# A change to a kernel

A Trainium2 kernel in raw Bass. Each change is traced through the code before it is run; then its result is given, and at the end why.

## The inputs

From the reference program:

~~~python
kernel_name = 'mk_conv_preact_d4_conv_nchw512_r4_a10635'
~~~

The reference program's inputs, by name, type and shape:

~~~text
x: float32 [4, 128, 16, 16]
L0_conv_Wq: float32 [128, 128]
L0_conv_bq: float32 [128]
L0_conv_Wk: float32 [128, 128]
L0_conv_bk: float32 [128]
L0_conv_Wv: float32 [128, 128]
L0_conv_bv: float32 [128]
L0_conv_Wo: float32 [128, 128]
L0_conv_bo: float32 [128]
L1_conv_conv_w: float32 [128, 8, 3, 3]
L1_conv_bn1_gamma: float32 [128]
L1_conv_bn1_beta: float32 [128]
L1_conv_bn2_gamma: float32 [128]
L1_conv_bn2_beta: float32 [128]
L1_conv_prelu_a: float32 [128]
L2_conv_dw_w: float32 [128, 1, 3, 3]
L2_conv_dw_b: float32 [128]
L2_conv_bn1_g: float32 [128]
L2_conv_bn1_b: float32 [128]
L2_conv_bn1_m: float32 [128]
L2_conv_bn1_v: float32 [128]
L2_conv_pw_w: float32 [128, 128, 1, 1]
L2_conv_pw_b: float32 [128]
L2_conv_bn2_g: float32 [128]
L2_conv_bn2_b: float32 [128]
L2_conv_bn2_m: float32 [128]
L2_conv_bn2_v: float32 [128]
L3_conv_w_qkv: float32 [384, 128]
L3_conv_w_out: float32 [128, 128]
L3_conv_b_out: float32 [128]
~~~

## The kernel

This version passes the check below. Parts that the changes do not touch are left out, as marked.

~~~python
import concourse.bass as bass
from concourse import mybir
from contextlib import ExitStack
B, C, H, W = 4, 128, 16, 16
N = H * W
HALF = N // 2
TAPS = 9
PH, PW = H + 2, W + 2
GN_GROUP = C // 32
CONV_GROUP = C // 16
HEAD = 16
CONV_FAN = CONV_GROUP * TAPS
EPS = 1e-5
PAIRS, HALFC = B // 2, C // 2
TILE = 32
# ... lines 16 to 23 left out
def columns(fields):
    at, out = 0, {}
    for name, width in fields:
        out[name] = slice(at, at + width)
        at += width
    return out, at
def build(nc, x, early, late, out):
# ... lines 31 to 35 left out
    LC, LATE_W = columns(LATE)
    x_v = x.rearrange("b c h w -> b c (h w)")
    out_v = out.rearrange("b c h w -> b c (h w)")
    ctx = ExitStack()
    with ctx:
        def sb(name, shape, dt=fp32):
            return ctx.enter_context(nc.sbuf_tensor(name, shape, dt))
        def sem(name):
            return ctx.enter_context(nc.semaphore(name))
# ... lines 45 to 91 left out
        xs = [sb(f"x{i}", [C, B, N] if i != 2 else [C, B, PH, PW]) for i in range(5)]
        x2_inside = xs[2][:, :, 1:H + 1, 1:W + 1]
# ... lines 94 to 125 left out
        pw_scaled = sb("pw_scaled", [C, 2 * PAIRS, C])
        l2_diag = sb("l2_scale_diag", [C, C])
        limit2 = sb("prune2_limit", [C, 1])
        amax = sb("amax", [C, B])
        floor = sb("floor", [C, B])
        x3_sum = sb("x3_sum", [C, B])
        mean_floor = sb("gn3_mean_floor", [C, B])
        out_bias = sb("out_bias", [C, B])
        q3 = sb("q3", [C, B, N])
        nmax3 = sb("nmax3", [C, B])
        e3 = sb("e3", [C, B, N])
        sum3 = sb("sum3", [C, B])
        rinv3 = sb("rinv3", [C, B])
        vt3 = sb("vt3", [C, B, 2, C])
        kt3 = sb("kt3", [C, B, 2, C])
        ctxT = sb("ctxT", [C, B, C])
        proj = sb("proj", [C, B, C])
        st = sb("gn_stats", [C, 4, B, 6])
        mv = sb("gn_mean_sq", [C, 4, B, 3])
        msq0 = sb("gn_mean_squared", [C, B])
        squares = sb("squares", [C, 2, B, N])
        gs = sb("gn_group", [C, 4, B, 2])
        ve = sb("gn_var_eps", [C, 4, B])
        rstd = sb("gn_rstd", [C, 4, B])
        x1_sum = sb("x1_half_sum", [C, B, 2])
        bn1_m = sb("bn1_mean", [C, B])
        bn1_msq = sb("bn1_squared_mean", [C, B])
        bn1_v = sb("bn1_channel_var", [C, B])
        bn1_dev = sb("bn1_deviation", [C, B])
        bn1_dev_sq = sb("bn1_deviation_sq", [C, B])
        bn1_sq = sb("bn1_mean_sq", [C, B])
        bn1_inv = sb("bn1_inv_var", [C, B])
        bn1_tmp = sb("bn1_products", [C, 2, B])
        bn1_e2 = sb("bn1_e2", [C, 2])
        bn_mv = sb("bn_mean_var", [C, 2, 2])
        bn_ve = sb("bn_var_eps", [C, 2])
        bn_rs = sb("bn_rstd", [C, 2])
        bn_scale = sb("bn_scale", [C, 2])
        bn_shift = sb("bn_shift", [C, 2])
        bn2_st = sb("bn2_stats", [C, B, 6])
        banks = [ctx.enter_context(nc.psum_tensor(f"bank{i}", [C, 512], fp32)) for i in range(8)]
        q_ps, k_ps = banks[0][:, 0:N], banks[1][:, 0:N]
        v_ps = banks[2][:, 0:N]
        s_ps = [banks[3], banks[4]]
        pt_ps = banks[5]
        o_ps = [banks[i][:, 0:N] for i in (6, 0, 6, 1)]
        setup_ps = banks[6]
        warm_ps = banks[4]
        conv_ps = [banks[i][:, 0:N] for i in (0, 1, 2, 5)]
        dw_ps = [[banks[i][:, 0:N] for i in pair] for pair in ((3, 4), (0, 1))]
        pw_ps = [banks[i][:, 0:N] for i in (6, 2, 3, 4)]
        linear_ps = [banks[3][:, 0:N], banks[4][:, 0:N]]
        late_warm_ps = banks[6]
        gap_warm_ps = banks[5]
        l2_row_ps = banks[4][:, N:N + C]
        k3_ps = [banks[(6, 2)[b % 2]][:, 0:N] for b in range(B)]
        vt_ps = banks[5][:, 0:N]
        kt_ps = banks[1][:, 0:N]
        pj_ps = [banks[i][:, 0:C] for i in (4, 4, 4, 5)]
        y_ps = [banks[i][:, 0:N] for i in (6, 2, 1, 3)]
        gn_ps = banks[7]
        cx_ps = [banks[(3, 7)[b % 2]][:, 0:C] for b in range(B)]
        x_in = [sem("x_in0"), sem("x_in1")]
        early_in = sem("early_in")
        late_in = sem("late_in")
        halves_in = sem("halves_in")
        stored = sem("stored")
        pool_step = sem("pool_step")
        dve_step = sem("dve_step")
        warm_ready = sem("warm_ready")
        gn_consts = sem("gn_consts")
        pool_consts = sem("pool_consts")
        sum_masks = sem("sum_masks")
        head_mask_ready = sem("head_mask_ready")
        conv_w_ready = sem("conv_w_ready")
        dw_diag_ready = sem("dw_diag_ready")
        tap_sum_ready, valid_ready = sem("tap_sum_ready"), sem("valid_ready")
        l2_consts = sem("l2_consts")
        borders = sem("borders")
        conv_sign_ready = sem("conv_sign_ready")
        setup_mm = sem("setup_mm")
        setup_done = sem("setup_done")
        sw_var_ready = sem("sw_var_ready")
        sw_rstd_ready = sem("sw_rstd_ready")
        stats_ready = [sem(f"stats_ready{i}") for i in range(4)]
        group_ready = [sem(f"group_ready{i}") for i in range(4)]
        group_read = [sem(f"group_read{i}") for i in range(4)]
        var_ready = [sem(f"var_ready{i}") for i in range(4)]
        rstd_ready = [sem(f"rstd_ready{i}") for i in range(4)]
        t_ready = [sem(f"t_ready{i}") for i in range(4)]
        q_mm, k_mm, v_mm = sem("q_mm"), sem("k_mm"), sem("v_mm")
        q_ready, k_ready, v_ready = sem("q_ready"), sem("k_ready"), sem("v_ready")
        s_mm = sem("s_mm")
        nmax_ready = sem("nmax_ready")
        exp_ready = sem("exp_ready")
        pt_mm, pt_ready = sem("pt_mm"), sem("pt_ready")
        o_mm = sem("o_mm")
        xb_ready = sem("xb_ready")
        v_late_ready = sem("v_late_ready")
        x1_square_ready, x1_sum_ready = sem("x1_square_ready"), sem("x1_sum_ready")
        x1_ready = sem("x1_ready")
        bn_var_ready, bn_rstd_ready = sem("bn_var_ready"), sem("bn_rstd_ready")
        bn_shift_ready = sem("bn_shift_ready")
        sign_ready = sem("sign_ready")
        conv_mm = sem("conv_mm")
        bn2_st_ready = sem("bn2_st_ready")
        h1_ready = sem("h1_ready")
        h1_neg_ready = sem("h1_neg_ready")
        bn2_mean_ready, bn2_scale_ready = sem("bn2_mean_ready"), sem("bn2_scale_ready")
        bn2_gm_ready, sw_gamma_ready = sem("bn2_gm_ready"), sem("sw_gamma_ready")
        conv_neg_ready, minus_x1_res_ready = sem("conv_neg_ready"), sem("minus_x1_res_ready")
        bn2_diag_ready, linear_mm = sem("bn2_diag_ready"), sem("linear_mm")
        x1_h1_ready = sem("x1_h1_ready")
        x2_ready = sem("x2_ready")
        dw_mm = sem("dw_mm")
        mean_diag_ready = sem("mean_diag_ready")
        dw_scale_ready = sem("dw_scale_ready")
        l2_diag_ready, l2_row_mm, pw_scaled_ready = sem("l2_diag_ready"), sem("l2_row_mm"), sem("pw_scaled_ready")
        h2_ready = sem("h2_ready")
        h2_max_ready = sem("h2_max_ready")
        pwT_ready = sem("pwT_ready")
        pw_mm = sem("pw_mm")
        floor_ready = sem("floor_ready")
        x3_ready = sem("x3_ready")
        x3_sum_ready = sem("x3_sum_ready")
        mean_floor_ready = sem("mean_floor_ready")
        ident_tile_ready, group_swap_ready = sem("ident_tile_ready"), sem("group_swap_ready")
        out_bias_ready = sem("out_bias_ready")
        k3_mm, q3_mm, vt3_mm = sem("k3_mm"), sem("q3_mm"), sem("vt3_mm")
        nmax3_ready, rinv3_ready = sem("nmax3_ready"), sem("rinv3_ready")
        e3_ready, vt3_ready = sem("e3_ready"), sem("vt3_ready")
        kt3_mm, kt3_ready = sem("kt3_mm"), sem("kt3_ready")
        cx_mm, cx_ready = sem("cx_mm"), sem("cx_ready")
        pj_mm, pj_ready = sem("pj_mm"), sem("pj_ready")
        y3_mm = sem("y3_mm")
        t3_ready = [sem(f"t3_ready{b}") for b in range(B)]
        q3_done = [sem(f"q3_done{b}") for b in range(B)]
        x4_ready = sem("x4_ready")
        SCALE = float(C) ** -0.5
        block = ctx.enter_context(nc.Block())
        @block.sync
        def _(sp):
            sp.dma_start(xs[0][:, 0, :], x_v[0]).then_inc(x_in[0], 16)
            sp.dma_start(xs[0][:, 1:B, :], x_v[1:B].rearrange("b c n -> c b n")).then_inc(x_in[1], 16)
            sp.dma_start(ep[:, :], early).then_inc(early_in, 16)
            sp.dma_start(lp[:, :], late).then_inc(late_in, 16)
            first = LC["l2_bias"].start
            for c in range(2):
                half = slice(c * HALFC, (c + 1) * HALFC)
                sp.dma_start(pw2[half, 0:2, :],
                             late[:, LC["pwT"]].rearrange("(r p) o -> p r o", r=2)).then_inc(halves_in, 16)
                sp.dma_start(l2p[half, 0:2, :],
                             late[:, first:first + 9].rearrange("(r p) f -> p r f", r=2)
                             ).then_inc(halves_in, 16)
            sp.dma_start(l2p[:, 2, :], late[:, first + 1:first + 10]).then_inc(halves_in, 16)
            pw_swap = late[:, LC["pwT"]].rearrange("(r s p) o -> s p r o", r=2, s=2)
            l2_swap = late[:, first:first + 9].rearrange("(r s p) f -> s p r f", r=2, s=2)
            for quarter in range(TILES):
                to = slice(quarter * TILE, (quarter + 1) * TILE)
# ... lines 285 to 294 stand in the diff
            def step(ins):
                steps[0] += 1
                ins.then_inc(pool_step, 1)
                pool.wait_ge(pool_step, steps[0])
            def same_block(tile, size):
                inner = [[0, size]] if tile.shape[1] == C else []
                step(nc.gpsimd.affine_select(out=tile[:, :], in_=tile[:, :], compare_op=ALU.is_ge,
                                             fill=0.0, base=0, pattern=[[-size, C // size]] + inner,
                                             channel_multiplier=1))
                return nc.gpsimd.affine_select(out=tile[:, :], in_=tile[:, :], compare_op=ALU.is_ge,
                                               fill=0.0, base=size - 1,
                                               pattern=[[size, C // size]] + inner,
                                               channel_multiplier=-1)
            nc.gpsimd.memset(warm[:, :], 1.0).then_inc(warm_ready, 1)
            nc.gpsimd.memset(ones[:, :], 1.0)
            step(nc.gpsimd.memset(eps_row[:, :], 0.0))
            nc.gpsimd.memset(eps_row[:, 1:4:2], EPS)
            nc.gpsimd.memset(minus_half[:, :], -0.5)
            nc.gpsimd.memset(minus_one[:, :], -1.0)
            nc.gpsimd.memset(plus_half[:, :], 0.5)
            step(nc.gpsimd.memset(group_avg[:, :], 1.0 / GN_GROUP))
            same_block(group_avg, GN_GROUP).then_inc(gn_consts, 1)
            step(nc.gpsimd.memset(ident[:, :], 0.0))
            nc.gpsimd.affine_select(out=ident[:, :], in_=ident[:, :], compare_op=ALU.not_equal,
                                    fill=1.0, base=0, pattern=[[-1, C]],
                                    channel_multiplier=1).then_inc(pool_consts, 1)
            def root(out_ap, in_ap):
                n = in_ap.shape[1]
                return nc.gpsimd.tensor_tensor(out_ap, in_ap, minus_half[:, 0:n], ALU.pow)
            pool.wait_ge(var_ready[0], 1)
            root(rstd[:, 0, 0:1], ve[:, 0, 0:1]).then_inc(rstd_ready[0], 1)
            pool.wait_ge(early_in, 16)
            for i, name in enumerate(("bv", "bo")):
                ins = nc.gpsimd.tensor_scalar(bias_rows[:, i, :], ones[:, :], ep[:, EC[name]], 0.0,
                                              ALU.mult, ALU.add)
            ins.then_inc(pool_consts, 1)
            def other_roots():
                pool.wait_ge(var_ready[0], 2)
                root(rstd[:, 0, 1:B], ve[:, 0, 1:B]).then_inc(rstd_ready[0], 1)
            def x_bias(b):
                pool.wait_ge(setup_done, 2)
                pool.wait_ge(x_in[min(b, 1)], 16)
                nc.gpsimd.tensor_tensor(xb[:, b, :].rearrange("p (a c) -> p a c", a=2),
                                        xs[0][:, b, :].rearrange("p (a c) -> p a c", a=2),
                                        v_bias.unsqueeze(1).to_broadcast([C, 2, C]),
                                        ALU.add).then_inc(xb_ready, 1)
            def conv_masks():
                step(nc.gpsimd.memset(conv_mask[:, :], 1.0))
                step(same_block(conv_mask, CONV_GROUP))
            def conv_weights(taps):
                pool.wait_ge(conv_sign_ready, 1)
                groups = C // CONV_GROUP
                for tap in taps:
                    ins = nc.gpsimd.tensor_tensor(
                        conv_w[:, tap, :].rearrange("p (g o) -> p g o", o=CONV_GROUP),
                        conv_sign[:, tap, :].unsqueeze(1).to_broadcast([C, groups, CONV_GROUP]),
                        conv_mask[:, :].unsqueeze(2).to_broadcast([C, groups, CONV_GROUP]), ALU.mult)
                ins.then_inc(conv_w_ready, 1)
            def x1_sums(b):
                pool.wait_ge(x1_ready, 2 * b + 2)
                nc.gpsimd.tensor_tensor(mv[:, 1, b, 0:1], x1_sum[:, b, 0:1], x1_sum[:, b, 1:2],
                                        ALU.add).then_inc(x1_sum_ready, 1)
# ... lines 357 to 359 left out
            def l2_constants():
                pool.wait_ge(halves_in, 16 * 13)
                bias, gain, beta, mean, var = (l2p[:, :, i] for i in range(0, 10, 2))
                step(nc.gpsimd.tensor_scalar(l2_ve[:, :], var, 1.0, EPS, ALU.mult, ALU.add))
# ... lines 364 to 367 left out
                step(nc.gpsimd.tensor_tensor(l2_shift[:, :], l2_t2[:, :], beta, ALU.add))
                nc.gpsimd.tensor_scalar(limit1[:, 0:2], l2_shift[:, 0:2], -1.0, DW_THRESH,
                                        ALU.mult, ALU.add)
                nc.gpsimd.tensor_scalar(limit1[:, 2:4], l2_shift[:, 3:5], -1.0, DW_THRESH,
                                        ALU.mult, ALU.add)
                nc.gpsimd.tensor_scalar(limit2[:, :], l2_shift[:, 2:3], -1.0, PW_THRESH,
                                        ALU.mult, ALU.add).then_inc(l2_consts, 1)
            def sum_mask():
                nc.gpsimd.tensor_scalar(group_sum[:, :], group_avg[:, :], 1.0 / N, 0.0,
                                        ALU.mult, ALU.add).then_inc(sum_masks, 1)
            def tap_sums():
# ... lines 379 to 381 left out
                nc.gpsimd.tensor_tensor(rows[:, 0, :], taps[:, 1, :], taps[:, 2, :], ALU.add)
                step(nc.gpsimd.tensor_tensor(rows[:, 2, :], taps[:, 0, :], taps[:, 1, :], ALU.add))
                step(nc.gpsimd.tensor_tensor(rows[:, 1, :], rows[:, 2, :], taps[:, 2, :], ALU.add))
                nc.gpsimd.tensor_tensor(sums[:, :, 0], rows[:, :, 1], rows[:, :, 2], ALU.add)
                step(nc.gpsimd.tensor_tensor(sums[:, :, 2], rows[:, :, 0], rows[:, :, 1], ALU.add))
                nc.gpsimd.tensor_tensor(sums[:, :, 1], sums[:, :, 2], rows[:, :, 2],
                                        ALU.add).then_inc(tap_sum_ready, 1)
            def group_swaps():
                there = group_swap[:, :].rearrange("p (h s o) -> p s h o", h=2, s=2)
                here = group_avg[:, :].rearrange("p (h s o) -> p s h o", h=2, s=2)
                for side in range(2):
                    ins = nc.gpsimd.tensor_scalar(there[:, side], here[:, 1 - side], 1.0 / N, 0.0,
                                                  ALU.mult, ALU.add)
# ... lines 395 to 416 left out
            def x3_sum_less_floor(b):
                pool.wait_ge(x3_ready, b + 1)
                nc.gpsimd.tensor_scalar(mv[:, 3, b, 0:1], floor[:, b:b + 1], -float(N),
                                        x3_sum[:, b:b + 1], ALU.mult,
                                        ALU.add).then_inc(x3_sum_ready, 1)
            def mean_with_floor(b):
                pool.wait_ge(group_read[3], b + 1)
                nc.gpsimd.tensor_tensor(mean_floor[:, b:b + 1], gs[:, 3, b, 0:1], floor[:, b:b + 1],
                                        ALU.add).then_inc(mean_floor_ready, 1)
            def norm3_second(b):
                pool.wait_ge(mean_floor_ready, b + 1)
                pool.wait_ge(rstd_ready[3], b + 1)
                nc.gpsimd.tensor_scalar(t3[:, b, :], xs[3][:, b, :], mean_floor[:, b:b + 1],
# ... lines 430 to 435 left out
            def out_bias_less_floor(b):
                pool.wait_ge(floor_ready, b + 1)
                nc.gpsimd.tensor_tensor(out_bias[:, b:b + 1], lp[:, LC["b_out"]], floor[:, b:b + 1],
# ... lines 439 to 497 left out
        def _(act):
# ... lines 499 to 508 left out
            def dw_diagonal(tap):
                if tap == 0:
                    act.wait_ge(ident_tile_ready, 1)
                at = LC["dw"].start + tap
                nc.scalar.activation(dw_diag[:, tap, :], ident_tile[:, :], ACT.Copy,
                                     scale=lp[:, at:at + 1]).then_inc(dw_diag_ready, 1)
            def valid_sum_out():
                act.wait_ge(tap_sum_ready, 1)
                image = valid_sum[:, :].rearrange("p (h w) -> p h w", h=H)
                edge, inside = slice(0, H, H - 1), slice(1, H - 1)
# ... lines 519 to 538 left out
            def x1_square(b):
                act.wait_ge(x1_ready, 2 * b + 2)
                nc.scalar.activation(squares[:, 0, b, :], xs[1][:, b, :], ACT.Square,
# ... lines 542 to 580 left out
            def square_sum3(b):
                act.wait_ge(x3_ready, b + 1)
                nc.scalar.activation(squares[:, 1, b, :], xs[3][:, b, :], ACT.Square,
# ... lines 584 to 601 left out
            def q3_out(b):
                act.wait_ge(q3_mm, b + 1)
                nc.scalar.activation(q3[:, b, :], q_ps, ACT.Copy).then_inc(q3_done[b], 1)
# ... lines 605 to 612 left out
            def project_out(b):
                act.wait_ge(pj_mm, b + 1)
                act.wait_ge(rinv3_ready, b + 1)
                nc.scalar.activation(proj[:, b, :], pj_ps[b], ACT.Copy,
# ... lines 617 to 690 left out
        def _(dve):
# ... lines 692 to 703 left out
            step(nc.vector.memset(xs[2][:, :, :, :].rearrange("p b h w -> p (b h w)"), 0.0), "x2_border")
            def tile_consts():
                dve.wait_ge(pool_consts, 1)
                nc.vector.tensor_reduce(ident_tile[:, :],
                                        ident[:, :].rearrange("p (g o) -> p o g", g=TILES),
                                        X_AXIS, ALU.add).then_inc(ident_tile_ready, 1)
            def gn_stats(layer, b):
                step(nc.vector.bn_stats(st[:, layer, b, :], xs[layer][:, b, :]), "stats", layer, b)
# ... lines 712 to 714 left out
            def gn_mean_sq(layer, b):
                settle("aggr", layer, b)
                nc.vector.scalar_tensor_tensor(
                    out=mv[:, layer, b, 2:3], in0=mv[:, layer, b, 0:1], scalar=mv[:, layer, b, 0:1],
                    in1=mv[:, layer, b, 1:2], op0=ALU.mult, op1=ALU.add).then_inc(stats_ready[layer], 1)
            def group_out(layer, b):
                dve.wait_ge(group_ready[layer], b + 1)
                nc.vector.tensor_tensor(gs[:, layer, b, :], gn_ps[:, 0:2], eps_row[:, 0:2],
                                        ALU.add).then_inc(group_read[layer], 1)
# ... lines 724 to 729 left out
            def normalise(layer, b, dst, roots_done):
# ... lines 731 to 734 left out
                nc.vector.tensor_scalar(dst, xs[layer][:, b, :], mean, rstd[:, layer, b:b + 1],
# ... lines 736 to 756 left out
            nc.vector.tensor_tensor(mv[:, 0, 1:B, 2], mv[:, 0, 1:B, 1], msq0[:, 1:B],
                                    ALU.add).then_inc(stats_ready[0], 1)
            def other_group_vars():
                dve.wait_ge(group_ready[0], 2)
                nc.vector.tensor_tensor(
                    gs[:, 0, 1:B, :], gn_ps[:, 0:2 * (B - 1)].rearrange("p (b f) -> p b f", f=2),
                    eps_row[:, 0:2].unsqueeze(1).to_broadcast([C, B - 1, 2]),
                    ALU.add).then_inc(group_read[0], 1)
# ... lines 765 to 771 left out
            def sw_stats():
                dve.wait_ge(late_in, 16)
                step(nc.vector.bn_stats(sw_st[:, :], w_out), "sw_st")
                step(nc.vector.tensor_scalar(one_minus_a[:, :], lp[:, LC["prelu"]], -1.0, 1.0,
                                             ALU.mult, ALU.add), "one_minus_a")
# ... lines 777 to 785 left out
            def sw_abs_sum():
                settle("sw_dev")
                step(nc.vector.tensor_reduce(sw_abs[:, :], sw_dev[:, :], X_AXIS, ALU.add,
# ... lines 789 to 803 left out
            def k_out(b):
                dve.wait_ge(k_mm, b + 1)
                nc.vector.tensor_scalar(k[:, b, :], k_ps, ep[:, EC["bk"]], None,
                                        ALU.add).then_inc(k_ready, 1)
# ... lines 808 to 815 left out
            def x1_out(b):
# ... lines 817 to 819 left out
                for par in range(2):
                    side = slice(par * HALF, (par + 1) * HALF)
                    nc.vector.scalar_tensor_tensor(
                        out=xs[1][:, b, side], in0=o_ps[b][:, side], scalar=rinv[:, b, par:par + 1],
                        in1=xb[:, b, side], op0=ALU.mult, op1=ALU.add,
# ... lines 825 to 844 left out
            def bn1_mean_sq():
# ... lines 846 to 855 left out
                step(nc.vector.tensor_tensor(bn1_sq[:, :], bn1_dev_sq[:, :], bn1_v[:, :], ALU.add),
# ... lines 857 to 861 left out
            def bn1_mean():
                settle("bn1_e2")
                step(nc.vector.tensor_scalar(bn1_e2[:, 1:2], bn1_e2[:, 0:1], EPS, None, ALU.add),
# ... lines 865 to 908 left out
            def bn2_var():
                dve.wait_ge(bn2_mean_ready, 1)
                settle("sw_sq")
                nc.vector.tensor_scalar(bn_ve[:, 1:2], bn_mv[:, 1, 1:2], sw_sq[:, :], EPS,
                                        ALU.mult, ALU.add).then_inc(bn_var_ready, 1)
            def linear_parts():
                dve.wait_ge(t_ready[1], 2)
                step(nc.vector.tensor_scalar(res_beta[:, :, :], res[:, 0:2, :], lp[:, LC["bn2_beta"]],
                                             None, ALU.add), "res_beta")
                settle("res_beta")
                nc.vector.scalar_tensor_tensor(
                    out=minus_x1_res[:, :, :], in0=xs[1][:, 0:2, :], scalar=-1.0,
# ... lines 921 to 928 left out
            def h1_out(b):
                dve.wait_ge(bn2_scale_ready, 1)
                nc.vector.scalar_tensor_tensor(
                    out=h1[:, b, :], in0=conv_ps[b], scalar=bn_scale[:, 1:2], in1=res[:, b, :],
                    op0=ALU.mult, op1=ALU.add).then_inc(h1_ready, 1)
            def x1_h1_out(b):
                dve.wait_ge(bn_shift_ready, 2)
                dve.wait_ge(h1_ready, b + 1)
                nc.vector.scalar_tensor_tensor(
                    out=x1_h1[:, b, :], in0=h1[:, b, :], scalar=bn_shift[:, 1:2],
                    in1=xs[1][:, b, :], op0=ALU.subtract, op1=ALU.add).then_inc(x1_h1_ready, 1)
# ... lines 940 to 948 left out
            def x2_out(b):
                dve.wait_ge(h1_neg_ready, b + 1)
                dve.wait_ge(x1_h1_ready, b - 1)
                nc.vector.scalar_tensor_tensor(
                    out=x2_inside[:, b], in0=square(h1_neg[:, b, :]), scalar=one_minus_a[:, :],
                    in1=square(x1_h1[:, b, :]), op0=ALU.mult, op1=ALU.add,
                    accum_out=mv[:, 2, b, 0:1]).then_inc(x2_ready, 1)
            def means2(p):
                dve.wait_ge(group_ready[2], p + 1)
                nc.vector.tensor_tensor(gs2[:, p, :], gn_ps[:, 0:6], eps_row[:, :],
                                        ALU.add).then_inc(group_read[2], 1)
            def pw_scale():
                dve.wait_ge(l2_row_mm, 1)
                dve.wait_ge(halves_in, 16 * 13)
                nc.vector.tensor_tensor(pw_scaled[:, :, :], pw2[:, :, :],
                                        l2_row_ps.unsqueeze(1).to_broadcast([C, 2 * PAIRS, C]),
                                        ALU.mult).then_inc(pw_scaled_ready, 1)
            def prune1_max(p, r):
                dve.wait_ge(dw_mm, 2 * p + r + 1)
                dve.wait_ge(dw_scale_ready, p + 1)
                if r == 0:
                    dve.wait_ge(h2_ready, 2 * p + 1)
                nc.vector.tensor_scalar(h2_linear[:, p, r, :], dw_ps[p][r], dw_scale[:, p, r:r + 1], None,
                                        ALU.mult, ALU.max,
                                        accum_out=amax1[:, p, r:r + 1]).then_inc(h2_max_ready, 1)
            def prune1_weights(p, r):
                dve.wait_ge(h2_max_ready, 2 * p + (1 if r == 1 else 2))
                if p == 0 and r == 1:
                    dve.wait_ge(pw_scaled_ready, 1)
                nc.vector.scalar_tensor_tensor(
                    out=pw_kept[:, p, r, :], in0=amax1[:, p, r:r + 1].to_broadcast([C, C]),
                    scalar=limit1[:, 2 * p + r:2 * p + r + 1], in1=pw_scaled[:, 2 * p + r, :], op0=ALU.is_ge,
                    op1=ALU.mult).then_inc(pwT_ready, 1)
            def prune2_max(b):
                dve.wait_ge(pw_mm, b + 1)
                step(nc.vector.tensor_reduce(amax[:, b:b + 1], pw_ps[b], X_AXIS, ALU.max),
                     "amax", b)
            def prune2_floor(b):
                settle("amax", b)
                nc.vector.scalar_tensor_tensor(
                    out=floor[:, b:b + 1], in0=amax[:, b:b + 1], scalar=limit2[:, :],
                    in1=l2_shift[:, 2:3], op0=ALU.is_lt,
                    op1=ALU.subtract).then_inc(floor_ready, 1)
            def x3_out(b):
                dve.wait_ge(floor_ready, b + 1)
                nc.vector.scalar_tensor_tensor(
                    out=square(xs[3][:, b, :]), in0=square(pw_ps[b]), scalar=floor[:, b:b + 1],
                    in1=x2_inside[:, b], op0=ALU.max, op1=ALU.add,
                    accum_out=x3_sum[:, b:b + 1]).then_inc(x3_ready, 1)
            def norm3(b):
                normalise(3, b, t3[:, b, :], b + 1)
            def q3_out(b):
                dve.wait_ge(q3_mm, b + 1)
                nc.vector.tensor_copy(q3[:, b, :], q_ps).then_inc(q3_done[b], 1)
            def k3_max(b):
                dve.wait_ge(k3_mm, b + 1)
                nc.vector.tensor_reduce(nmax3[:, b:b + 1], k3_ps[b], X_AXIS, ALU.max,
                                        negate=True).then_inc(nmax3_ready, 1)
            def context_out(b):
                dve.wait_ge(cx_mm, b + 1)
                if b == 0:
                    dve.wait_ge(head_mask_ready, 1)
# ... lines 1011 to 1021 stand in the diff
            other_group_vars()
            sw_variance()
            sw_abs_sum()
            norm0(1)
            norm0(2)
            row_max(0)
            k_out(1)
            norm0(3)
            rinv_out(0)
            row_max(1)
            k_out(2)
            sw_scale()
            sw_products()
            k_out(3)
            row_max(2)
            rinv_out(1)
            x1_out(0)
            rinv_out(2)
            row_max(3)
            v_late_out(2)
            rinv_out(3)
            x1_out(1)
            v_late_out(3)
            group_out(1, 0)
            group_var(1, 0)
            x1_out(2)
            group_out(1, 1)
            norm1(0)
            group_var(1, 1)
            x1_out(3)
            group_out(1, 2)
            norm1(1)
            group_var(1, 2)
            x1_channel_mean()
            x1_channel_var()
            group_out(1, 3)
            group_var(1, 3)
            bn1_mean_sq()
            bn1_mean()
            bn1_var()
            bn1_gamma_mean()
            norm1(2)
            norm1(3)
            bn1_threshold()
            linear_parts()
            pw_scale()
            bn2_stats(0)
            bn2_stats(1)
            bn2_stats(2)
            bn2_stats(3)
            bn2_aggr()
            bn2_var()
            bn2_gamma_mean()
            h1_minus_out(0)
            h1_minus_out(1)
            bn2_scale()
            bn2_minus_shift()
            x2_first_out(0)
            x2_first_out(1)
            h1_out(2)
            h1_out(3)
            x1_h1_out(2)
            x1_h1_out(3)
            x2_out(2)
            x2_out(3)
            means2(0)
            prune1_max(0, 1)
            prune1_weights(0, 1)
            prune1_max(0, 0)
            prune1_weights(0, 0)
            means2(1)
            prune2_max(0)
            prune2_floor(0)
            prune2_max(1)
            x3_out(0)
            prune2_floor(1)
            x3_out(1)
            group_out(3, 0)
            group_var(3, 0)
            norm3(0)
            prune1_max(1, 1)
            group_out(3, 1)
            prune1_weights(1, 1)
            group_var(3, 1)
            prune1_max(1, 0)
            prune1_weights(1, 0)
# ... lines 1108 to 1115 stand in the diff
            group_out(3, 2)
            group_var(3, 2)
            group_out(3, 3)
# ... lines 1119 to 1128 stand in the diff
            context_out(3)
            q3_out(3)
            x4_out(1)
            x4_out(2)
            x4_out(3)
        @block.tensor
        def _(pe):
            def keep_warm(count, bank=warm_ps):
                for _ in range(count):
                    nc.tensor.matmul(bank[:, 0:N], warm[:, 0:C], warm[:, :],
                                     start=True, stop=True)
            last_in_bank7 = []
            def take_bank7(read, count):
                if last_in_bank7:
                    pe.wait_ge(*last_in_bank7.pop())
                last_in_bank7.append((read, count))
            def group_means(layer, b):
                if layer == 0:
                    pe.wait_ge(stats_ready[0], 1)
                else:
                    pe.wait_ge(sum_masks, 1)
                    pe.wait_ge(x1_square_ready, b + 1)
                    pe.wait_ge(x1_sum_ready, b + 1)
                take_bank7(group_read[layer], b + 1)
                nc.tensor.matmul(gn_ps[:, 0:2], (group_avg, group_sum)[layer][:, :],
                                 mv[:, layer, b, 0:3:2],
                                 start=True, stop=True).then_inc(group_ready[layer], 1)
            def fold_weights():
                pe.wait_ge(early_in, 16)
                nc.tensor.matmul(setup_ps[:, 0:C], ep[:, EC["wv"]], ep[:, EC["woT"]],
                                 start=True, stop=True)
            def fold_bias():
                pe.wait_ge(pool_consts, 2)
                nc.tensor.matmul(setup_ps[:, C:2 * C], bias_rows[:, 0, :], ep[:, EC["woT"]],
                                 start=True, stop=False)
                nc.tensor.matmul(setup_ps[:, C:2 * C], bias_rows[:, 1, :], ident[:, :],
                                 start=False, stop=True).then_inc(setup_mm, 1)
            def other_group_means():
                pe.wait_ge(stats_ready[0], 2)
                take_bank7(group_read[0], 2)
                nc.tensor.matmul(gn_ps[:, 0:2 * (B - 1)].rearrange("p (b f) -> p b f", f=2),
                                 group_avg[:, :], mv[:, 0, 1:B, 0:3:2],
                                 start=True, stop=True).then_inc(group_ready[0], 1)
            def project_q(b):
                pe.wait_ge(t_ready[0], b + 1)
                if b >= 1:
                    pe.wait_ge(q_ready, b)
                nc.tensor.matmul(q_ps, ep[:, EC["wqT"]], t0[:, b, :],
                                 start=True, stop=True).then_inc(q_mm, 1)
            def project_k(b):
                pe.wait_ge(t_ready[0], b + 1)
                if b >= 1:
                    pe.wait_ge(k_ready, b)
                nc.tensor.matmul(k_ps, ep[:, EC["wkT"]], t0[:, b, :],
                                 start=True, stop=True).then_inc(k_mm, 1)
# ... lines 1184 to 1205 left out
            def transpose_prob(b):
                if b >= 1:
                    pe.wait_ge(pt_ready, b)
                for par in range(2):
                    pe.wait_ge(exp_ready, 2 * b + par + 1)
                    for j in range(2):
                        at = (2 * j + par) * C
                        ins = nc.tensor.transpose(pt_ps[:, at:at + C],
# ... lines 1214 to 1257 left out
            def tile_of(p, i, r):
                side = (r % 2, 1 - r % 2)[p]
                at = (2 * i + side) * TILE
                return dw_ps[p][r // 2][at:at + TILE]
            def depthwise(p, tap):
# ... lines 1263 to 1269 left out
                for r in range(TILES):
                    of = slice(r * TILE, (r + 1) * TILE)
                    for i in range(2):
                        nc.tensor.matmul(tile_of(p, i, r), dw_diag[of, tap, :],
                                         xs[2][of, 2 * p + i, dy:dy + H, dx:dx + W],
                                         start=(tap == 0), stop=False)
            def group_means2(p):
# ... lines 1277 to 1283 left out
                for i in range(2):
                    to = slice(i * HALFC, (i + 1) * HALFC)
# ... lines 1286 to 1290 left out
            def less_mean(p):
                pe.wait_ge(valid_ready, 4)
                pe.wait_ge(mean_diag_ready, p + 1)
                for r in range(TILES):
                    of = slice(r * TILE, (r + 1) * TILE)
# ... lines 1296 to 1306 left out
            def pointwise(p):
# ... lines 1308 to 1312 left out
                for r in (1, 0):
                    pe.wait_ge(h2_ready, 2 * p + r + 1)
                    pe.wait_ge(pwT_ready, 2 * p + 2 - r)
                    for c in range(2):
                        of = slice(c * HALFC, (c + 1) * HALFC)
# ... lines 1318 to 1322 left out
            def project_k3(b):
                pe.wait_ge(t3_ready[b], 1)
                if b < 2:
                    pe.wait_ge(x3_ready, b + 1)
                else:
                    pe.wait_ge(e3_ready, b - 1)
                nc.tensor.matmul(k3_ps[b], wqkv[1], t3[:, b, :],
                                 start=True, stop=True).then_inc(k3_mm, 1)
# ... lines 1331 to 1333 left out
                    pe.wait_ge(h2_ready, 4)
                    pe.wait_ge(h2_max_ready, 4)
                else:
                    pe.wait_ge(q3_done[b - 1], 1)
                nc.tensor.matmul(q_ps, wqkv[0], t3[:, b, :], start=True, stop=True).then_inc(q3_mm, 1)
            def project_v3(b):
                pe.wait_ge(t3_ready[b], 1)
                if b == 0:
                    pe.wait_ge(h1_ready, B)
                else:
                    pe.wait_ge(vt3_ready, b)
                for j in range(2):
                    ins = nc.tensor.matmul(vt_ps[:, j * C:(j + 1) * C], t3[:, b, j * C:(j + 1) * C],
                                           wqkv[2], start=True, stop=True)
                ins.then_inc(vt3_mm, 1)
            def transpose_k(b):
                if b == 0:
                    pe.wait_ge(h2_ready, 4)
                    pe.wait_ge(h2_max_ready, 4)
                else:
                    pe.wait_ge(kt3_ready, b)
                pe.wait_ge(e3_ready, b + 1)
                for j in range(2):
                    ins = nc.tensor.transpose(kt_ps[:, j * C:(j + 1) * C],
                                              e3[:, b, j * C:(j + 1) * C], ident[:, :])
                ins.then_inc(kt3_mm, 1)
            def context(b):
                pe.wait_ge(kt3_ready, b + 1)
                pe.wait_ge(vt3_ready, b + 1)
                if b % 2 == 1:
                    take_bank7(cx_ready, b + 1)
                elif b == 0:
                    pe.wait_ge(x3_ready, 3)
                else:
                    pe.wait_ge(cx_ready, b - 1)
                for j in range(2):
                    ins = nc.tensor.matmul(cx_ps[b], vt3[:, b, j, :], kt3[:, b, j, :],
                                           start=(j == 0), stop=(j == 1))
                ins.then_inc(cx_mm, 1)
            def project_context(b):
                pe.wait_ge(cx_ready, b + 1)
                if b == 0:
                    pe.wait_ge(x3_ready, B)
                elif b < 3:
                    pe.wait_ge(pj_ready, b)
                else:
                    pe.wait_ge(vt3_ready, B)
                nc.tensor.matmul(pj_ps[b], ctxT[:, b, :], lp[:, LC["woutT"]],
                                 start=True, stop=True).then_inc(pj_mm, 1)
            def output(b):
                pe.wait_ge(q3_done[b], 1)
                pe.wait_ge(pj_ready, b + 1)
                if b < 2:
                    pe.wait_ge(e3_ready, b + 3)
                elif b == 2:
# ... lines 1389 to 1396 stand in the diff
            group_means(0, 0)
            keep_warm(5)
            fold_weights()
            keep_warm(2)
            project_k(0)
            other_group_means()
            fold_bias()
            project_q(0)
            project_v(0)
            scores(0)
            project_q(1)
            project_k(1)
            project_v(1)
            scores(1)
            project_q(2)
            project_k(2)
            transpose_prob(0)
            project_q(3)
            project_k(3)
            scores(2)
            attend(0)
            transpose_prob(1)
            scores(3)
            project_v(2)
            transpose_prob(2)
            attend(1)
            project_v(3)
            group_means(1, 0)
            transpose_prob(3)
            attend(2)
            group_means(1, 1)
            attend(3)
            l2_scale_row()
            group_means(1, 2)
            keep_warm(3, late_warm_ps)
            group_means(1, 3)
            keep_warm(24, late_warm_ps)
            conv(0)
            conv(1)
            conv(2)
            conv(3)
            pe.wait_ge(pw_scaled_ready, 1)
            keep_warm(11)
            known_linear_part(0)
            known_linear_part(1)
            conv_linear_part(0)
            conv_linear_part(1)
            keep_warm(4, late_warm_ps)
            depthwise(0, 0)
            depthwise(0, 1)
            depthwise(0, 2)
            group_means2(0)
            depthwise(0, 3)
            depthwise(0, 4)
            depthwise(0, 5)
            depthwise(0, 6)
            depthwise(0, 7)
            depthwise(0, 8)
            less_mean(0)
            depthwise(1, 0)
            group_means2(1)
            depthwise(1, 1)
            depthwise(1, 2)
            pointwise(0)
            depthwise(1, 3)
            depthwise(1, 4)
            depthwise(1, 5)
            depthwise(1, 6)
            depthwise(1, 7)
            group_means3(0)
            depthwise(1, 8)
            less_mean(1)
            group_means3(1)
            keep_warm(3, gap_warm_ps)
            project_v3(0)
            project_k3(0)
            pointwise(1)
            project_q3(0)
            transpose_k(0)
            project_k3(1)
            project_v3(1)
            project_q3(1)
            group_means3(2)
            context(0)
            group_means3(3)
# ... lines 1482 to 1490 stand in the diff
            transpose_k(3)
            project_context(1)
            output(0)
            context(2)
            context(3)
            project_q3(3)
            project_context(2)
            project_context(3)
            output(1)
            output(2)
            output(3)
def kernel(**inputs):
    import numpy as np
    import concourse.bacc as bacc
    from concourse.bass_utils import run_bass_kernel_spmd
    def arr(name):
        return np.ascontiguousarray(np.asarray(inputs[name]))
    def col(*names):
        return np.stack([arr(n) for n in names], axis=1)
    conv = arr("L1_conv_conv_w").reshape(C // CONV_GROUP, CONV_GROUP, CONV_GROUP, TAPS)
    early = [arr("L0_conv_Wq").T, arr("L0_conv_Wk").T, arr("L0_conv_Wv"), arr("L0_conv_Wo").T,
             col("L0_conv_bq", "L0_conv_bk", "L0_conv_bv", "L0_conv_bo")]
    late = [conv.transpose(0, 2, 3, 1).reshape(C, TAPS * CONV_GROUP),
            arr("L1_conv_conv_w").reshape(C, CONV_FAN), arr("L2_conv_dw_w").reshape(C, TAPS),
            col("L1_conv_bn1_gamma", "L1_conv_bn1_beta", "L1_conv_bn2_gamma", "L1_conv_bn2_beta",
                "L1_conv_prelu_a", "L2_conv_dw_b", "L2_conv_pw_b", "L2_conv_bn1_g", "L2_conv_bn2_g",
                "L2_conv_bn1_b", "L2_conv_bn2_b", "L2_conv_bn1_m", "L2_conv_bn2_m", "L2_conv_bn1_v",
                "L2_conv_bn2_v", "L3_conv_b_out"),
            arr("L2_conv_pw_w").reshape(C, C).T, arr("L3_conv_w_qkv").T, arr("L3_conv_w_out").T]
    arrays = {"x": arr("x"), "early": np.ascontiguousarray(np.concatenate(early, axis=1)),
              "late": np.ascontiguousarray(np.concatenate(late, axis=1))}
    nc = bacc.Bacc("TRN2", target_bir_lowering=False, num_devices=1)
    args = [nc.dram_tensor(f"in_{name}", a.shape, mybir.dt.float32, kind="ExternalInput").ap()
            for name, a in arrays.items()]
    out = nc.dram_tensor("out", (B, C, H, W), mybir.dt.float32, kind="ExternalOutput").ap()
    build(nc, *args, out)
    r = run_bass_kernel_spmd(nc, [{f"in_{name}": a for name, a in arrays.items()}], core_ids=[0])
    return r.results[0]["out"]
~~~

## The check

Each version is built for the chip and then run in the instruction-level simulator with its race detector on. The run must end, and the outputs must be finite and agree with the reference within bounds. A version can fail by a data race, a semaphore race, a deadlock, NaN or inf, wrong values, a read of memory that it has not written, or a refusal by the build. The simulator fills memory that was never written with NaN and refuses most reads of bytes that still belong to an earlier tile.

## Change 1, to the kernel above

~~~diff
--- before.py
+++ after.py
@@ -285,10 +285,14 @@
                 side = 1 - quarter % 2
                 sp.dma_start(pw2[to, 2:4, :], pw_swap[side]).then_inc(halves_in, 16)
                 sp.dma_start(l2p[to, 3:5, :], l2_swap[side]).then_inc(halves_in, 16)
-            for b in range(B):
+            for b in range(B - 1):
                 sp.wait_ge(x4_ready, b + 1)
                 sp.dma_start(out_v[b], xs[4][:, b, :]).then_inc(stored, 16)
-            sp.wait_ge(stored, 16 * B)
+            for part in range(2):
+                sp.wait_ge(x4_ready, B + part)
+                side = slice(part * HALF, (part + 1) * HALF)
+                sp.dma_start(out_v[B - 1][:, side], xs[4][:, B - 1, side]).then_inc(stored, 16)
+            sp.wait_ge(stored, 16 * (B + 1))
         @block.gpsimd
         def _(pool):
             steps = [0]
@@ -1011,11 +1015,13 @@
                 nc.vector.tensor_tensor(ctxT[:, b, :], cx_ps[b], head_mask[:, :],
                                         ALU.mult).then_inc(cx_ready, 1)
             def x4_out(b):
-                dve.wait_ge(y3_mm, b + 1)
                 dve.wait_ge(out_bias_ready, b + 1)
-                nc.vector.scalar_tensor_tensor(out=xs[4][:, b, :], in0=y_ps[b],
-                                               scalar=out_bias[:, b:b + 1], in1=xs[3][:, b, :],
-                                               op0=ALU.add, op1=ALU.add).then_inc(x4_ready, 1)
+                for at in (range(0, N, HALF) if b == B - 1 else (0,)):
+                    part = slice(at, at + (HALF if b == B - 1 else N))
+                    dve.wait_ge(y3_mm, b + 1 + at // HALF)
+                    nc.vector.scalar_tensor_tensor(out=xs[4][:, b, part], in0=y_ps[b][:, part],
+                                                   scalar=out_bias[:, b:b + 1], in1=xs[3][:, b, part],
+                                                   op0=ALU.add, op1=ALU.add).then_inc(x4_ready, 1)
             sw_stats()
             sw_aggr()
             k_out(0)
@@ -1108,8 +1114,8 @@
             k3_max(0)
             prune2_max(2)
             prune2_floor(2)
+            prune2_max(3)
             x3_out(2)
-            prune2_max(3)
             prune2_floor(3)
             x3_out(3)
             k3_max(1)
@@ -1119,10 +1125,10 @@
             group_var(3, 3)
             norm3(2)
             context_out(0)
+            norm3(3)
             k3_max(2)
-            norm3(3)
+            k3_max(3)
             context_out(1)
-            k3_max(3)
             q3_out(2)
             x4_out(0)
             context_out(2)
@@ -1389,8 +1395,10 @@
                     pe.wait_ge(kt3_ready, B)
                 else:
                     pe.wait_ge(cx_ready, 3)
-                nc.tensor.matmul(y_ps[b], proj[:, b, :], q3[:, b, :],
-                                 start=True, stop=True).then_inc(y3_mm, 1)
+                for at in (range(0, N, HALF) if b == B - 1 else (0,)):
+                    part = slice(at, at + (HALF if b == B - 1 else N))
+                    nc.tensor.matmul(y_ps[b][:, part], proj[:, b, :], q3[:, b, part],
+                                     start=True, stop=True).then_inc(y3_mm, 1)
             pe.wait_ge(warm_ready, 1)
             keep_warm(14)
             pe.wait_ge(gn_consts, 1)
@@ -1482,9 +1490,9 @@
             transpose_k(1)
             project_k3(2)
             project_v3(2)
+            project_k3(3)
             context(1)
             project_context(0)
-            project_k3(3)
             transpose_k(2)
             project_q3(2)
             project_v3(3)
~~~

### Trace

1. The diff, hunk by hunk.
 - SP: stores of batches 0 to 2 stay whole. Batch 3 is stored in halves after `x4_ready` 4 and 5. The final `stored` wait is 16 * 5.
 - DVE `x4_out`: for b = 3, two instructions over columns 0:128 and 128:256 of `y_ps[3]` (bank 3), waiting `y3_mm` 4 and 5.
 - DVE order: `prune2_max(3)` moves ahead of `x3_out(2)` (banks 4 and 3, `amax`).
 - DVE order: `norm3(3)`, `k3_max(2)`, `k3_max(3)`, `context_out(1)` replaces `k3_max(2)`, `norm3(3)`, `context_out(1)`, `k3_max(3)`.
 - PE `output(3)`: two matmuls into the halves of bank 3, each adding 1 to `y3_mm`.
 - PE order: `project_k3(3)` (bank 2) moves ahead of `context(1)` and `project_context(0)`.

2. SP stores. `range(B - 1)` gives b = 0, 1, 2 with waits 1, 2, 3. Then part 0 waits 4 and stores columns 0:128; part 1 waits 5 and stores 128:256. `x4_ready` increments are 1 for each of b = 0, 1, 2 and 2 for b = 3, total 5. DMAs posted are 3 + 2 = 5, each adding 16, total 80, and the last wait is 16 * (4 + 1) = 80. Every byte of batch 3 is stored once, after its producing instruction has completed. The full total is the only `stored` value waited on, so mixed completions of several DMAs cannot satisfy it early.

3. Trips of `x4_out`. For b = 0 the loop is `(0,)`, `part` is 0:256 and the wait is `y3_mm` 1. For b = 2 the wait is 3. For b = 3, `at` = 0 waits 4 + 0 = 4 and `at` = 128 waits 4 + 1 = 5. The PE posts 1, 2, 3 for whole batches, then 4 and 5. Both halves are written by matmul before being read. The out bias wait stays 4. Shapes are [128, 128] for output, PSUM input and SBUF input, with one PSUM tensor input, which is legal on VectorE. Counts close.

4. `prune2_max(3)` before `x3_out(2)`. Can the wait `pw_mm` 4 depend on `x3_out(2)`? `pointwise(1)` yields the second pair, and PE reaches `context(0)`, which waits `x3_ready` 3, only later. The printed waits inside `pointwise` are `h2_ready` and `pwT_ready`, up to 4; the DVE producers of `pwT_ready`, `prune1_weights(1, 1)` and `(1, 0)`, precede this place. Lines 1308 to 1312 are omitted. `amax` columns 2 and 3 are separate, and `prune2_floor(3)` still settles its own entry. No cycle appears in the printed lines.

5. `norm3(3)` before `k3_max(2)`. Its input statistics need `group_out(3, 3)` and `group_var(3, 3)`, both earlier on DVE, and `group_means3(3)`, earlier on PE than the moved projection. `context_out(0)` ahead of it needs `context(0)`, also earlier on PE. The Pool and ACT call order for the last root is omitted; nothing printed makes it wait on `k3_max(2)`.

6. `project_k3(3)` before `context(1)`. It waits `t3_ready[3]`, supplied by `norm3(3)`, and `e3_ready` 2. Could ACT need the now later `project_context(0)` before that exponent? `transpose_k(1)` already waits `e3_ready` 2 and stands earlier on PE, so this wait adds nothing to that side. Bank 2 last held `k3_ps[1]`; ACT's exponent of batch 1 follows `nmax3_ready` 2 in the data flow, and its completion is the waited value. The exponent body itself is omitted.
 On DVE, `k3_max(2)` needs `k3_mm` 3 from `project_k3(2)`, and `k3_max(3)` needs 4 from the moved call. Both calls precede `context(1)`, while `context_out(1)` now follows both maxima. PE does not need `cx_ready` 2 before `project_k3(3)`. No printed cycle results.

7. Bank 3 before `output(3)`. The previous user is `cx_ps[2]`, and `pe.wait_ge(cx_ready, 3)` waits until `context_out(2)` has read it. `q3_done[3]` and `pj_ready` 4 cover the operands. The first half-matmul therefore enters a free bank. The second has `start=True` too: this clears bits over the bank's zero region but keeps data, and there is no open accumulation, so the finished first half keeps its values.

8. Does anything order the second half-matmul against the DVE read of the first? On PE the loop is `nc.tensor.matmul(y_ps[b][:, part], ...).then_inc(y3_mm, 1)` for 0:128, then immediately the same for 128:256, with no wait between. On DVE the first trip passes `dve.wait_ge(y3_mm, b + 1 + at // HALF)` at value 4, which the first matmul alone supplies, then reads `in0=y_ps[b][:, part]` over bank 3 columns 0:128. PE may at that time be writing bank 3 columns 128:256 on the same 128 partitions. The bytes are disjoint, but the bank and all four quadrants are the same.

9. Could earlier DVE work close it by delay? `x4_out(1)` and `x4_out(2)` may keep DVE busy while PE finishes, but they supply no semaphore edge from the second matmul to this first read. Value 5 is waited only before the second trip. The PSUM page of the Trainium skill says a TensorE write and a VectorE read of one bank and quadrant must be guarded by bank, not address, and that disjoint columns collide as well. Thus the pair is unordered.

10. Does the surrounding kernel guard such pairs? `pe.wait_ge(pw_scaled_ready, 1)` precedes `keep_warm(11)`, whose writes cover bank 4 columns 0:256, while the DVE read of `l2_row_ps` covers columns 256:384. That wait separates disjoint columns of one bank, precisely the form of edge absent in step 8.

11. Weighing. The reorders and store counts close as far as the printed lines reach; omitted ACT and Pool order leaves a small deadlock chance. The split of batch 3 introduces a definite unordered PE write and DVE read in bank 3. The forecast is a reported PSUM bank conflict on the last output, with values otherwise correct.

Verdict before the run: it fails with a data race (chance of passing: 8 in 100).

### Result

The version failed with a data race.

~~~text
PsumBankConflict: PSUM bank conflict (core 0): DVE READ(bank3) and the earlier PE WRITE(bank3) both use PSUM bank 3, partitions 0-31, and nothing orders them: the earlier instruction is PE instruction #395 and engine DVE is only synchronized with PE instructions through #394.
Prior Instruction I-1338 :  PE Matmult out=[dt.float32@bank3_set+128:[[512, 128], [1, 128]]] in=[dt.float32@q3_set+896:[[1024, 128], [1, 128]], dt.float32@proj_set+384:[[512, 128], [1, 128]]] start_tensor_calc=True stop_tensor_calc=True tile_size=(128, 128) tile_position=(0, 0)  update:S[y3_mm]++1
Current Instruction I-744 : DVE TensorScalarPtr wait:S[y3_mm]>=4 out=[dt.float32@x4_set+768:[[1024, 128], [1, 128]]] in=[dt.float32@bank3_set:[[512, 128], [1, 128]], dt.float32@out_bias_set+3:[[4, 128], [1, 1]], dt.float32@x3_set+768:[[1024, 128], [1, 128]]] op0=AluOpType.add reverse0=False op1=AluOpType.add reverse1=False apply_transpose=False is_tensor_scalar_addr=False is_scalar_tensor_tensor=True is_tensor_tensor_scan=False negate_second_output=False  update:S[x4_ready]++1
~~~

## Trying a fix

Step 8 found this fault. PE instruction #395, I-1338, writes bank 3 from column 128; DVE I-744 waits only for `y3_mm` 4 and reads columns 0:128, synchronized through #394. The second half needs another bank: `q_ps`, bank 0, is free once `q3_done[3]` has fired.

~~~diff
--- before.py
+++ after.py
@@ -1020,5 +1020,6 @@
                     part = slice(at, at + (HALF if b == B - 1 else N))
                     dve.wait_ge(y3_mm, b + 1 + at // HALF)
-                    nc.vector.scalar_tensor_tensor(out=xs[4][:, b, part], in0=y_ps[b][:, part],
+                    y_part = (q_ps if at else y_ps[b])[:, part]
+                    nc.vector.scalar_tensor_tensor(out=xs[4][:, b, part], in0=y_part,
                                                    scalar=out_bias[:, b:b + 1], in1=xs[3][:, b, part],
                                                    op0=ALU.add, op1=ALU.add).then_inc(x4_ready, 1)
@@ -1398,5 +1399,6 @@
                 for at in (range(0, N, HALF) if b == B - 1 else (0,)):
                     part = slice(at, at + (HALF if b == B - 1 else N))
-                    nc.tensor.matmul(y_ps[b][:, part], proj[:, b, :], q3[:, b, part],
+                    y_part = (q_ps if at else y_ps[b])[:, part]
+                    nc.tensor.matmul(y_part, proj[:, b, :], q3[:, b, part],
                                      start=True, stop=True).then_inc(y3_mm, 1)
             pe.wait_ge(warm_ready, 1)
~~~

The first read uses bank 3 while the second matmul writes bank 0. `output(3)` already waits for `q3_done[3]`, so the last read of bank 0 is over, and the DVE reads the second half only after `y3_mm` 5. All counts and the allocation stay. No later use of bank 0 is printed. A fault hidden behind this one is unlikely, since the message names nearly the last work of the kernel. Chance of passing: 93 in 100.

The patched version passed the check.

The pass confirms that with the second half in `q_ps`, bank 0, the simulator finds no conflict left and the values agree; the patched version was not run on a chip. The patch cures the fault. It adds no wait and gives up no part of the change: the split matmul, read and store and all the reorders stay, and the first read may still overlap the second matmul. No run tested either hunk alone.

## Why change 1 failed

The deciding rule is on the Trainium skill's PSUM page: two engines are guarded by bank and quadrant, not by address, and disjoint columns still collide.

Before the change, batch 3 had one matmul and one read, so a wait for `y3_mm` 4 covered the whole write of its bank.

The fault could show on a chip too: by that page an overlap raises `PSUM_COLLISION` and mostly gives the reader wrong data. How often these two would overlap was not measured.

The trace in hindsight. The forecast was right. Step 8 decided it, with step 9 ruling out delay as an order. The recounts hold: `stored` 80, `x4_ready` 5, `y3_mm` 5, and columns 256:384 for `l2_row_ps` in step 10. Steps 4, 5 and 6 rested partly on left-out lines of `pointwise`, the Pool and ACT order and the exponent body. The patched version keeps all those reorders, so the simulator's pass settles their doubts of deadlock for the checker. It also keeps the split store and its count of step 2.

To carry over. When a PSUM output is written in parts so that another engine can start on the first, check whether the parts share a bank and quadrant. If they do, a wait for the first write does not order the read against the next write, even with disjoint columns.
